# A change to a kernel

A Trainium2 kernel in Tile for eight cores. Each change is traced through the code before it is run; then its result is given, and at the end why.

## The inputs

From the reference program:

~~~python
kernel_name = 'mk_xattn_seq_d2_seqx_r4_44d6f7'
~~~

The reference program's inputs, by name, type and shape, before any split over the cores:

~~~text
x: bfloat16 [2, 512, 320]
ctx_768: bfloat16 [2, 1024, 192]
L0_xattn_Wq: bfloat16 [320, 320]
L0_xattn_Wk: bfloat16 [192, 320]
L0_xattn_Wv: bfloat16 [192, 320]
L0_xattn_Wq_ca: bfloat16 [4, 320]
L0_xattn_Wk_ca: bfloat16 [192, 320]
L0_xattn_Wv_ca: bfloat16 [192, 320]
L0_xattn_Wout: bfloat16 [320, 320]
L0_xattn_b_out: bfloat16 [320]
L1_xattn_n1_g: bfloat16 [320]
L1_xattn_n1_b: bfloat16 [320]
L1_xattn_q1: bfloat16 [320, 320]
L1_xattn_k1: bfloat16 [320, 320]
L1_xattn_v1: bfloat16 [320, 320]
L1_xattn_o1_w: bfloat16 [320, 320]
L1_xattn_o1_b: bfloat16 [320]
L1_xattn_n2_g: bfloat16 [320]
L1_xattn_n2_b: bfloat16 [320]
L1_xattn_q2: bfloat16 [320, 320]
L1_xattn_k2: bfloat16 [192, 320]
L1_xattn_v2: bfloat16 [192, 320]
L1_xattn_o2_w: bfloat16 [320, 320]
L1_xattn_o2_b: bfloat16 [320]
L1_xattn_n3_g: bfloat16 [320]
L1_xattn_n3_b: bfloat16 [320]
L1_xattn_ff_w1: bfloat16 [320, 2560]
L1_xattn_ff_b1: bfloat16 [2560]
L1_xattn_ff_w2: bfloat16 [1280, 320]
L1_xattn_ff_b2: bfloat16 [320]
~~~

## The kernel

This version passes the check below. Lines that stand in the diff are not repeated here, as marked.

~~~python
import numpy as np
import ml_dtypes
from concourse import bass, mybir
from concourse.kernels.custom_comms.operand import DstId, remote_transfer
from concourse.libnrt import (
    PhysicalAddress,
    get_dma_mask_from_physical,
    logical_to_physical_core_id,
)
BF = mybir.dt.bfloat16
F32 = mybir.dt.float32
ACT = mybir.ActivationFunctionType
ALU = mybir.AluOpType
POOL = mybir.EngineType.Pool
EPS = 1e-5
CW = 51
def input_shard_spec():
    return {}
def _phys(node4):
    return [logical_to_physical_core_id(lg, node4, trn_type="TRN2") for lg in range(128)]
def _bf(a):
    return np.ascontiguousarray(np.asarray(a, np.float32).astype(ml_dtypes.bfloat16))
def _ap(base, *dims):
    return bass.AP(base.tensor, base.offset, [base.ap[0], *[list(d) for d in dims]])
def kernel(tc, ins, outs):
    nc = tc.nc
    out = outs[0]
    V, A, PE, G, SP = nc.vector, nc.scalar, nc.tensor, nc.gpsimd, nc.sync
    I = {k: v for k, v in ins.items()}
    W0 = lambda n: I["L0_xattn_" + n]
    W1 = lambda n: I["L1_xattn_" + n]
    idx = np.linspace(0, 191, 512).astype(np.int64)
    gat = np.zeros((4, CW, 128), np.float32)
    for q in range(4):
        for r in range(128):
            gat[q, idx[128 * q + r] - 47 * q, r] = 1.0
    msk = np.zeros((128, 4), np.float32)
    for p in range(128):
        msk[p, (p // 16) % 4] = 1.0
    c_gat = nc.inline_tensor(_bf(gat.reshape(4 * CW, 128)), "c_gat")
    c_id = nc.inline_tensor(_bf(np.eye(128)), "c_id")
    msk2 = np.zeros((128, 6), np.float32)
    msk2[:, 0:4] = msk
    for p in range(80):
        msk2[p, 4 + p // 40] = 1.0
    c_msk = nc.inline_tensor(_bf(msk2), "c_msk")
    pid = SP.partition_id()
    batch = pid // 4
    quad = pid % 4
    from contextlib import ExitStack
    with ExitStack() as st:
        wp = st.enter_context(tc.sbuf_pool(name="wp", bufs=1))
        kp = st.enter_context(tc.sbuf_pool(name="kp", bufs=2))
        pp = st.enter_context(tc.sbuf_pool(name="pp", bufs=4))
        psS = st.enter_context(tc.psum_pool(name="psS", bufs=2))
        psO = st.enter_context(tc.psum_pool(name="psO", bufs=2))
        psM = st.enter_context(tc.psum_pool(name="psM", bufs=2))
        def wt(name, shape, dt=BF):
# ... lines 59 to 117 stand in the diff
        SP.dma_start(out=w1[64:65, 2, :], in_=W1("ff_b1")[:].unsqueeze(0))
# ... lines 119 to 134 stand in the diff
        G.memset(cva[:, :, 40:41], 1.0)
        vs = [wt("vs%d" % h, [64, 10, 33]) for h in range(2)]
        ks = [wt("ks%d" % h, [128, 64, 3]) for h in range(2)]
# ... lines 138 to 154 stand in the diff
        def peers(arm, dests, per):
            ph = _phys(arm.node_id_4 & 1)
            lg = arm.logical % 128
            base = lg - lg % 8
            me = ph[lg]
            taken, res = 0, []
            for d in dests:
                pd = ph[base + d]
                free = get_dma_mask_from_physical(me, pd) & ~taken
                es = [e for e in range(16) if free >> e & 1][:per]
                assert len(es) == per
                m = sum(1 << e for e in es)
                taken |= m
# ... lines 168 to 188 stand in the diff
                [(dst, m)] = peers(arm, [0], 8)
                cc.remote_dma_fused([
                    remote_transfer(dst_ids=[dst], dma_engine_mask=m, remote_sem=cc.sems[2 + h].sem,
                                    src=ypay[h][:], dst=ybuf[64 * h : 64 * h + 64, r, :])
                ])
                if r == 0:
                    cc.wait_inc(cc.sems[2 + h], 64, acquire=[ybuf[:]])
        def M(shape, dt=F32, name="M"):
            return psM.tile(shape, dt, name="M")
        def dup(base, n, step=160, cnt=64):
            return _ap(base, (step, 2), (1, cnt))
# ... lines 200 to 237 stand in the diff
            for c in range(4):
                PE.transpose(ps[:, c * 128 : (c + 1) * 128], xb[:, c, 80 * t : 80 * t + 80], ident[:])
            if t % 2 == 0:
                A.copy(out=xbT[:, t, :], in_=ps[:])
            else:
                V.tensor_copy(out=xbT[:, t, :], in_=ps[:])
        ps = M([80, 4, CW])
        for t in range(4):
# ... lines 246 to 251 stand in the diff
            S = psS.tile([128, 2, 512], F32, name="S")
            for c in range(2):
                for t in range(4):
                    mm(S[:, c, t * 2 * CW : (t + 1) * 2 * CW], xbT[:, t, (2 * g + c) * 128 : (2 * g + c + 1) * 128],
                       qc[:, t].rearrange("p i q -> p (i q)"), True, True)
            P = pp.tile([128, 2, 8 * CW], BF, name="Pc")
            A.activation(P[:], S[:, :, 0 : 8 * CW], ACT.Exp, scale=S40)
            for c in range(2):
                for hd in range(8):
# ... lines 261 to 316 stand in the diff
            if extra is not None:
                mm(ps[:], extra[0], extra[1], False, False)
            for c, n in KC:
                mm(ps[:], OT[0:n, c, :], w[0:n, c, :], False, c == 2)
            x = wt("%s%d" % (name, h), [64, 320], F32)
            V.tensor_tensor(out=x[:], in0=ps[:], in1=resid, op=ALU.add)
            return x
        def lnorm(x, s, h):
            bs = kp.tile([64, 6], F32, name="bs")
            V.bn_stats(out=bs[:], in_=x[:])
            ag = kp.tile([64, 2], F32, name="ag")
            V.bn_aggr(out=ag[:], in_=bs[:])
            ve = kp.tile([64, 1], F32, name="ve")
            V.tensor_scalar(out=ve[:], in0=ag[:, 1:2], scalar1=EPS, scalar2=None, op0=ALU.add)
            rs = kp.tile([64, 1], F32, name="rs")
            G.tensor_tensor(out=rs[:], in0=ve[:], in1=nhalf[:], op=ALU.pow)
            z = kp.tile([64, 320], BF, name="z")
            V.tensor_scalar(out=z[:], in0=x[:], scalar1=ag[:, 0:1], scalar2=rs[:], op0=ALU.subtract, op1=ALU.mult)
            ps = M([128, 3, 64], BF)
            for c, n in KC:
                PE.transpose(ps[0:n, c, :], z[:, c * 128 : c * 128 + n], ident[0:64, 0:64])
            for c, n in KC:
# ... lines 339 to 359 stand in the diff
            for u in range(2):
                for j in range(2):
                    mm(S[:, j, u * 256 : (u + 1) * 256], kfn(64 * j, u),
                       qb[64 * j : 64 * j + 64, u].rearrange("p s q -> p (s q)"), True, True)
            P = pp.tile([128, 2, 512], BF, name="P")
            A.activation(P[:], S[:], ACT.Exp, scale=0.25)
            for j in range(2):
                for u in range(2):
                    for s in range(2):
                        o = u * 256 + s * 128
                        p = 4 * u + 2 * j + s
                        mm(O[:, p, :], P[:, j, o : o + 128], vfn(p), first and j == 0 and u == 0 and s == 0, last,
# ... lines 372 to 399 stand in the diff
            for c, n in KC:
                PE.transpose(ps[0:n, c, 0:CW], hs[:, c * 128 : c * 128 + n], ident[0:CW, 0:CW])
            V.tensor_copy(out=t[:, 0:2, :], in_=ps[:, 0:2, 0:CW])
# ... lines 403 to 410 stand in the diff
                mm(ps[:, t, :], wq[0:n, c, 80 * t : 80 * t + 80], caT[0:n, c, :], c == 0, c == 2)
        q2c = bd("q2c", ps[:], CW)
        k2cT = wt("k2cT", [80, 4, 4])
        tok = [_ap(ctxT[:, k, 4 * 128 + 127 : 4 * 128 + 128], (128, 4)) for k in range(2)]
        ps = M([80, 4, 4])
        for t in range(4):
            for k in range(2):
                mm(ps[:, t, :], wkca[:, k, 80 * t : 80 * t + 80], tok[k], k == 0, k == 1)
        V.tensor_copy(out=k2cT[:], in_=ps[:])
        ps = M([4, 320])
        for k in range(2):
            mm(ps[:], tok[k], wvca[:, k, :], k == 0, k == 1)
        V.tensor_copy(out=cva[:, :, 0:40], in_=ps[:].rearrange("p (h d) -> p h d", h=8))
        S = psS.tile([128, 2, 512], F32, name="S")
        for t in range(4):
            mm(S[0:4, 0, t * 2 * CW : (t + 1) * 2 * CW], k2cT[:, t, :], q2c[:, t].rearrange("p i q -> p (i q)"), True, True)
        P2 = wt("P2", [4, 8 * CW])
        A.activation(P2[:], S[0:4, 0, 0 : 8 * CW], ACT.Exp, scale=S40)
        O2 = psM.tile([CW, 8, 41], F32, name="M")
        for hd in range(8):
            mm(O2[:, hd, :], P2[:, hd * CW : (hd + 1) * CW], cva[:, hd, :], hd == 0, True, skip_group_check=True)
        ca2T = caTr(norm_ca(O2, "cahs2"), "ca2T")
        ps = M([CW, 320])
        for c, n in KC:
# ... lines 435 to 451 stand in the diff
            V.tensor_copy(out=vs[h][:, :, 0:32], in_=ps[:].rearrange("p (t d) -> p t d", t=10))
            send_kv(h)
# ... lines 454 to 480 stand in the diff
            l1_tail(O1[qh], QB1[qh], [kself(kh, c) for c in range(2)], [vself(kh, c) for c in range(2)], last)
        selfpart(0, 0, True, False)
        selfpart(1, 0, True, False)
        selfpart(0, 1, False, True)
        def chainB(h):
            OT = o_norm(O1[h], 10, 16, h)
            x2 = o_proj(OT, o1, o1b, None, X1[h][:], "x2", h)
            hs = lnorm(x2, 1, h)
            return x2, qbd(qkT(q2, hs))
        X2, QB2 = [None, None], [None, None]
        X2[0], QB2[0] = chainB(0)
        selfpart(1, 1, False, True)
# ... lines 493 to 502 stand in the diff
                for c in range(4 * g, 4 * g + 4):
                    l1_main(O, QB2[h], kx(c), vx(c), c == 0, False)
                cs = range(4 * g, 4 * g + 4)
                l1_tail(O, QB2[h], [kx(c) for c in cs], [vx(c) for c in cs], g == 1)
            return O
        def chainC(h, O):
            OT = o_norm(O, 10, 16, h)
            x3 = o_proj(OT, o2, o2b, None, X2[h][:], "x3", h)
            hs = lnorm(x3, 2, h)
            return x3, hs
        def ffproj(hs, off):
            ps = psS.tile([128, 2, 512], F32, name="S")
            f = ps[:].rearrange("p a b -> p (a b)")
            for u in range(10):
                for c, n in ((0, 128), (1, 128), (2, 65)):
                    mm(f[:, u * 64 : (u + 1) * 64], w1[0:n, c, off + u * 128 : off + (u + 1) * 128], hs[0:n, c, :], c == 0, c == 2)
            return f
        Oc = cross(0)
        x3, hs3 = chainC(0, Oc)
        X3, H3 = [x3, None], [hs3, None]
        Oc = cross(1)
        X3[1], H3[1] = chainC(1, Oc)
        for h in range(2):
            fg = ffproj(H3[h], 1280)
            ge = kp.tile([128, 640], BF, name="ge")
            A.activation(ge[:], fg[:, 0:640], ACT.Gelu)
            fa = ffproj(H3[h], 0)
            pr = kp.tile([128, 640], BF, name="pr")
            V.tensor_tensor(out=pr[:], in0=fa[:, 0:640], in1=ge[:], op=ALU.mult)
            ps = M([64, 320])
            mm(ps[:], ones[0:1, :], fb2[:], True, False)
            for u in range(10):
                mm(ps[:], pr[:, u * 64 : (u + 1) * 64], w2[:, u, :], False, u == 9)
            V.tensor_tensor(out=ypay[h][:, 0:320], in0=ps[:], in1=X3[h][:], op=ALU.add)
            send_y(h)
            SP.dma_start(out=out[:].flatten_outer_dims().rearrange("(r a p) f -> a p r f", r=8, a=2)[h],
                         in_=ybuf[64 * h : 64 * h + 64, :, 0:320])
        cc.wait_inc(cc.sems[4], passed.remote_sem_inc(), acquire=[ybuf[:]])
~~~

## The check

Each version is built for the chip and then run in the instruction-level simulator with its race detector on. The run must end, and the outputs must be finite and agree with the reference within bounds. A version can fail by a data race, a semaphore race, a deadlock, NaN or inf, wrong values, a read of memory that it has not written, or a refusal by the build. The simulator fills memory that was never written with NaN and refuses most reads of bytes that still belong to an earlier tile. Tile gives a tile its slot at its first write; tiles of one tag take their slots in the order in which the code first writes them, while other ready work may be reordered; a deadlock over slots is found when the kernel is built.

## Change 1, to the kernel above

~~~diff
--- before.py
+++ after.py
@@ -59,59 +59,66 @@
             return wp.tile(shape, dt, name=name)
         xf = I["x"][:].flatten_outer_dims()
         cf = I["ctx_768"][:].flatten_outer_dims()
+        ident = wt("ident", [128, 128])
+        A.dma_start(out=ident[:], in_=c_id[:, :])
+        apid = A.partition_id()
+        aquad = apid % 4
+        xb = wt("xb", [128, 4, 320])
+        SP.dma_start(out=xb[:], in_=xf[bass.ds(batch * 512, 512), :].rearrange("(c p) d -> p c d", p=128))
         ctx = wt("ctx", [128, 8, 192])
         SP.dma_start(out=ctx[:], in_=cf[bass.ds(batch * 1024, 1024), :].rearrange("(p c) d -> p c d", p=128))
-        xo = wt("xo", [128, 320])
-        SP.dma_start(out=xo[:], in_=xf[bass.ds(pid * 128, 128), :])
-        xb = wt("xb", [128, 4, 320])
-        SP.dma_start(out=xb[:, :, 0:320], in_=xf[bass.ds(batch * 512, 512), :].rearrange("(c p) d -> p c d", p=128))
         cat = wt("cat", [4, CW])
         SP.dma_start(out=cat[:], in_=cf[bass.ds(batch * 1024 + 1020, 4), bass.ds(quad * 47, CW)])
-        gt = wt("gt", [CW, 128])
-        SP.dma_start(out=gt[:], in_=c_gat[bass.ds(quad * CW, CW), :])
-        xr = wt("xr", [64, 2, 320])
-        SP.dma_start(out=xr[:], in_=xf[bass.ds(pid * 128, 128), :].rearrange("(h p) d -> p h d", p=64))
-        ident = wt("ident", [128, 128])
-        A.dma_start(out=ident[:], in_=c_id[:, :])
+        wqca = wt("wqca", [4, 320])
+        A.dma_start(out=wqca[:], in_=W0("Wq_ca")[:])
         mask = wt("mask", [128, 6])
         A.dma_start(out=mask[:], in_=c_msk[:, :])
+        def slc(name, src, p, k):
+            t = wt(name, [p, k, 80])
+            A.dma_start(out=t[:], in_=src[:, bass.ds(aquad * 80, 80)].rearrange("(c p) n -> p c n", p=p))
+            return t
+        wks = slc("wks", W0("Wk"), 96, 2)
+        wqs = slc("wqs", W0("Wq"), 80, 4)
+        wvs = slc("wvs", W0("Wv"), 96, 2)
+        wkp = wt("wkp", [96, 2, 2, 64])
+        wqp = wt("wqp", [80, 4, 2, 64])
+        G.memset(wkp[:], 0.0)
+        G.memset(wqp[:], 0.0)
         def ld192(eng, name, src, pad=0):
             t = wt(name, [96, 2, 320 + pad])
             eng.dma_start(out=t[:, :, 0:320], in_=src[:].rearrange("(c p) n -> p c n", p=96))
-            if pad:
-                V.memset(t[:, :, 320:], 0.0)
             return t
-        def ld320(eng, name, src, n=320, pad=0, rows=128):
+        def ld320(eng, name, src, n=320, pad=0):
             t = wt(name, [128, 3, n + pad])
             eng.dma_start(out=t[:, 0:2, 0:n], in_=src[0:256, :].rearrange("(c p) n -> p c n", p=128))
             eng.dma_start(out=t[0:64, 2, 0:n], in_=src[256:320, :])
-            if pad:
-                V.memset(t[:, :, n:], 0.0)
             return t
         def ldrow(eng, name, src, n=320):
             t = wt(name, [1, n])
             eng.dma_start(out=t[:], in_=src[:].unsqueeze(0))
             return t
-        wk = ld192(A, "wk", W0("Wk"))
-        wq = ld320(A, "wq", W0("Wq"))
-        wqca = wt("wqca", [4, 320])
-        A.dma_start(out=wqca[:, 0:320], in_=W0("Wq_ca")[:])
-        wv = ld192(A, "wv", W0("Wv"))
+        wq = ld320(SP, "wq", W0("Wq"))
         wkca = ld192(SP, "wkca", W0("Wk_ca"))
         wvca = ld192(SP, "wvca", W0("Wv_ca"))
         wout = ld320(SP, "wout", W0("Wout"))
+        gt = wt("gt", [CW, 128])
+        SP.dma_start(out=gt[:], in_=c_gat[bass.ds(quad * CW, CW), :])
         b_out = ldrow(SP, "b_out", W0("b_out"))
+        xr = wt("xr", [64, 2, 320])
+        SP.dma_start(out=xr[:], in_=xf[bass.ds(pid * 128, 128), :].rearrange("(h p) d -> p h d", p=64))
+        ctxo = wt("ctxo", [128, 2, 192])
+        SP.dma_start(out=ctxo[:], in_=cf[bass.ds(batch * 1024 + quad * 256, 256), :].rearrange("(p c) d -> p c d", p=128))
+        k2 = ld192(SP, "k2", W1("k2"), 64)
+        v2 = ld192(SP, "v2", W1("v2"))
         lnv = wt("lnv", [6, 320])
         for i, n in enumerate(("n1_g", "n1_b", "n2_g", "n2_b", "n3_g", "n3_b")):
             SP.dma_start(out=lnv[i : i + 1, :], in_=W1(n)[:].unsqueeze(0))
-        q1 = ld320(SP, "q1", W1("q1"))
-        k1 = ld320(SP, "k1", W1("k1"))
+        k1 = ld320(SP, "k1", W1("k1"), pad=64)
         v1 = ld320(SP, "v1", W1("v1"))
-        k2 = ld192(SP, "k2", W1("k2"))
-        v2 = ld192(SP, "v2", W1("v2"))
+        q1 = ld320(SP, "q1", W1("q1"), pad=64)
         o1 = ld320(SP, "o1", W1("o1_w"))
         o1b = ldrow(SP, "o1b", W1("o1_b"))
-        q2 = ld320(SP, "q2", W1("q2"))
+        q2 = ld320(SP, "q2", W1("q2"), pad=64)
         o2 = ld320(SP, "o2", W1("o2_w"))
         o2b = ldrow(SP, "o2b", W1("o2_b"))
         w1 = ld320(SP, "w1", W1("ff_w1"), 2560)
@@ -119,16 +126,24 @@
         w2 = wt("w2", [128, 10, 320])
         SP.dma_start(out=w2[:], in_=W1("ff_w2")[:].rearrange("(c p) n -> p c n", p=128))
         fb2 = ldrow(SP, "fb2", W1("ff_b2"))
+        def dup_tail(w):
+            kn = w.shape[1]
+            if kn == 2:
+                G.tensor_copy(out=w[:, :, 320:384], in_=w[:, :, 256:320])
+            else:
+                G.tensor_copy(out=w[:, 0:2, 320:384], in_=w[:, 0:2, 256:320])
+                G.tensor_copy(out=w[0:64, 2, 320:384], in_=w[0:64, 2, 256:320])
         ones = wt("ones", [1, 64])
         G.memset(ones[:], 1.0)
-        lall = wt("lall", [128, 80], F32)
-        G.memset(lall[:], 1.0)
+        rall = wt("rall", [128, 64], F32)
+        G.memset(rall[:], 1.0)
         nhalf = wt("nhalf", [64, 1], F32)
         G.memset(nhalf[:], -0.5)
-        v0a = wt("v0a", [128, 8, 4, 81])
-        G.memset(v0a[:, :, :, 80:81], 1.0)
-        v2a = wt("v2a", [128, 8, 10, 33])
-        G.memset(v2a[:, :, :, 32:33], 1.0)
+        v0a = wt("v0a", [128, 8, 2, 41])
+        G.memset(v0a[:, :, :, 40:41], 1.0)
+        v2o = wt("v2o", [128, 2, 10, 33])
+        G.memset(v2o[:, :, :, 32:33], 1.0)
+        k2o = wt("k2o", [128, 3, 256])
         xa = wt("xa", [128, 4, 8, 41])
         G.memset(xa[:, :, :, 40:41], 1.0)
         cva = wt("cva", [4, 8, 41])
@@ -138,17 +153,23 @@
         hT = [[wt("hT%d_%d" % (s, h), [128, 3, 64]) for h in range(2)] for s in range(3)]
         for h in range(2):
             G.memset(vs[h][:, :, 32:33], 1.0)
-            G.memset(ks[h][64:128, :, 2:3], 0.0)
             G.memset(hT[2][h][64:65, 2, :], 1.0)
         ypay = [wt("ypay%d" % h, [64, 324]) for h in range(2)]
         for h in range(2):
             G.memset(ypay[h][:, 320:324], 0.0)
-        kall = wt("kall", [128, 2, 4, 192])
-        vall = wt("vall", [128, 2, 2, 330])
+        kall = [wt("kall%d" % h, [128, 4, 192]) for h in range(2)]
+        vall = [wt("vall%d" % h, [128, 2, 330]) for h in range(2)]
+        orv = [wt("orv%d" % h, [64, 4, 80]) for h in range(2)]
+        k2r = wt("k2r", [128, 4, 768])
+        v2r = wt("v2r", [128, 4, 660])
         ybuf = wt("ybuf", [128, 8, 324])
         G.memset(ybuf[:], 0.0)
         cc = st.enter_context(
-            tc.collective(replica_groups=[list(range(8))], shared_outs=[kall[:], vall[:], ybuf[:]], sems=5)
+            tc.collective(
+                replica_groups=[list(range(8))],
+                shared_outs=[t[:] for t in (*kall, *vall, *orv, k2r, v2r, ybuf)],
+                sems=8,
+            )
         )
         same = _phys(0) == _phys(1)
         narm = 128 if same else 512
@@ -168,21 +189,36 @@
                 res.append((DstId(rid=arm.pa.rid, pnc=PhysicalAddress.from_phys(pd).pnc), m))
             return res
         passed = cc.remote_sem_update_broadcast(cc.sems[4]).ins
-        def send_kv(h):
+        def flat(t):
+            return t.rearrange("p a b -> p (a b)") if len(t.shape) == 3 else t
+        def send_group(sem, per, build, acquire):
             for arm in tc.SwitchCoreId([POOL], n=narm):
                 r = arm.logical % 8
                 tr = []
-                for (dst, m) in peers(arm, range(r - r % 4, r - r % 4 + 4), 4):
+                lo = r - r % 4
+                for d, (dst, m) in enumerate(peers(arm, range(lo, lo + 4), 4)):
                     es = [e for e in range(16) if m >> e & 1]
-                    mk, mv = (1 << es[0]) | (1 << es[1]), (1 << es[2]) | (1 << es[3])
-                    tr.append(remote_transfer(dst_ids=[dst], dma_engine_mask=mk, remote_sem=cc.sems[h].sem,
-                                              src=ks[h][:].rearrange("p a b -> p (a b)"), dst=kall[:, h, r % 4, :]))
-                    hb = 64 * (r % 2)
-                    tr.append(remote_transfer(dst_ids=[dst], dma_engine_mask=mv, remote_sem=cc.sems[h].sem,
-                                              src=vs[h][:].rearrange("p a b -> p (a b)"),
-                                              dst=vall[hb : hb + 64, h, (r % 4) // 2, :]))
+                    pieces = build(r % 4, d)
+                    n = 4 // len(pieces)
+                    for i, (src, to) in enumerate(pieces):
+                        mk = sum(1 << e for e in es[n * i : n * i + n])
+                        tr.append(remote_transfer(dst_ids=[dst], dma_engine_mask=mk, remote_sem=cc.sems[sem].sem,
+                                                  src=src, dst=to))
                 cc.remote_dma_fused(tr)
-            cc.wait_inc(cc.sems[h], 16, acquire=[kall[:], vall[:]])
+            cc.wait_inc(cc.sems[sem], 16, acquire=acquire)
+        def send_kv(h):
+            def build(r, d):
+                hb = 64 * (r % 2)
+                return [(flat(ks[h][:]), kall[h][:, r, :]), (flat(vs[h][:]), vall[h][hb : hb + 64, r // 2, :])]
+            send_group(h, 2, build, [kall[h][:], vall[h][:]])
+        def send_o(h):
+            def build(r, d):
+                return [(on0[h][64 * (d % 2) : 64 * (d % 2) + 64, d // 2, :], orv[h][:, r, :])]
+            send_group(5 + h, 4, build, [orv[h][:]])
+        def send_k2():
+            def build(r, d):
+                return [(flat(k2o[:]), k2r[:, r, :]), (v2o[:].rearrange("p c t d -> p (c t d)"), v2r[:, r, :])]
+            send_group(7, 2, build, [k2r[:], v2r[:]])
         def send_y(h):
             for arm in tc.SwitchCoreId([POOL], n=narm):
                 r = arm.logical % 8
@@ -200,38 +236,22 @@
         def mm(o, l, r, start, stop, **kw):
             return PE.matmul(o, lhsT=l, rhs=r, start=start, stop=stop, **kw)
         nl = [0]
-        def norm_l(src, p):
-            n = src.shape[1]
-            V.tensor_copy(out=lall[0:p, nl[0] : nl[0] + n], in_=src)
+        def rcp(src, p):
+            n = int(np.prod(src.shape[1:]))
+            r = rall[0:p, nl[0] : nl[0] + n]
             nl[0] += n
-        ctxT = wt("ctxT", [96, 2, 1024])
-        for k in range(2):
-            for hf in range(2):
-                ps = M([96, 512], BF)
-                for c in range(4):
-                    PE.transpose(ps[:, c * 128 : (c + 1) * 128], ctx[:, hf * 4 + c, 96 * k : 96 * k + 96], ident[:])
-                if k == 0:
-                    V.tensor_copy(out=ctxT[:, k, hf * 512 : hf * 512 + 512], in_=ps[:])
-                else:
-                    A.copy(out=ctxT[:, k, hf * 512 : hf * 512 + 512], in_=ps[:])
-        xoT = wt("xoT", [128, 3, 128])
-        ps = M([128, 3, 128], BF)
-        for c in range(3):
-            n = 128 if c < 2 else 64
-            PE.transpose(ps[0:n, c, :], xo[:, c * 128 : c * 128 + n], ident[:])
-        V.tensor_copy(out=xoT[:, 0:2, :], in_=ps[:, 0:2, :])
-        V.tensor_copy(out=xoT[0:64, 2, :], in_=ps[0:64, 2, :])
+            if len(src.shape) == 3:
+                r = r.rearrange("p (a b) -> p a b", a=src.shape[1])
+            V.reciprocal(out=r, in_=src)
+            return r
         KC = ((0, 128), (1, 128), (2, 64))
         def bd(name, ps, n):
             t = wt(name, [80, 4, 2, n])
             for i in range(2):
                 V.tensor_scalar(out=t[:, :, i, :], in0=ps, scalar1=mask[0:80, 4 + i : 5 + i], scalar2=None, op0=ALU.mult)
             return t
-        ps = M([80, 4, 128])
-        for t in range(4):
-            for c, n in KC:
-                mm(ps[:, t, :], wq[0:n, c, 80 * t : 80 * t + 80], xoT[0:n, c, :], c == 0, c == 2)
-        q0 = [bd("q0_%d" % h, ps[:, :, 64 * h : 64 * h + 64], 64) for h in range(2)]
+        V.tensor_copy(out=wkp[:, :, :, 0:40], in_=wks[:].rearrange("p c (h d) -> p c h d", h=2))
+        V.tensor_copy(out=wqp[:, :, :, 0:40], in_=wqs[:].rearrange("p c (h d) -> p c h d", h=2))
         xbT = wt("xbT", [80, 4, 512])
         for t in range(4):
             ps = M([80, 512], BF)
@@ -246,6 +266,35 @@
             mm(ps[:, t, :], wqca[:, 80 * t : 80 * t + 80], cat[:], True, True)
         qc = bd("qc", ps[:], CW)
         G.tensor_copy(out=xa[:, :, :, 0:40], in_=xb[:].rearrange("p c (h d) -> p c h d", h=8))
+        ctxT = wt("ctxT", [96, 2, 1024])
+        def ctx_tr(hf):
+            for k in range(2):
+                ps = M([96, 512], BF)
+                for c in range(4):
+                    PE.transpose(ps[:, c * 128 : (c + 1) * 128], ctx[:, hf * 4 + c, 96 * k : 96 * k + 96], ident[:])
+                if k == 0:
+                    V.tensor_copy(out=ctxT[:, k, hf * 512 : hf * 512 + 512], in_=ps[:])
+                else:
+                    A.copy(out=ctxT[:, k, hf * 512 : hf * 512 + 512], in_=ps[:])
+        ctx_tr(0)
+        q0T = wt("q0T", [128, 512])
+        ps = M([128, 512])
+        for t in range(4):
+            mm(ps[:], wqp[:, t].rearrange("p h d -> p (h d)"), xbT[:, t, :], t == 0, t == 3)
+        V.tensor_copy(out=q0T[:], in_=ps[:])
+        k0T = wt("k0T", [128, 1024])
+        def k0proj(hf):
+            ps = M([128, 512])
+            for k in range(2):
+                mm(ps[:], wkp[:, k].rearrange("p h d -> p (h d)"), ctxT[:, k, hf * 512 : hf * 512 + 512], k == 0, k == 1)
+            V.tensor_copy(out=k0T[:, hf * 512 : hf * 512 + 512], in_=ps[:])
+        def v0proj(hf):
+            ps = M([128, 4, 80])
+            for c in range(4):
+                for k in range(2):
+                    mm(ps[:, c, :], ctxT[:, k, (hf * 4 + c) * 128 : (hf * 4 + c + 1) * 128], wvs[:, k, :], k == 0, k == 1)
+            V.tensor_copy(out=v0a[:, 4 * hf : 4 * hf + 4, :, 0:40], in_=ps[:].rearrange("p c (h d) -> p c h d", h=2))
+        k0proj(0)
         S40 = 40.0**-0.5
         Oca = psO.tile([CW, 8, 41], F32, name="O")
         for g in range(2):
@@ -261,56 +310,51 @@
                     mm(Oca[:, hd, :], P[:, c, hd * CW : (hd + 1) * CW], xa[:, 2 * g + c, hd, :],
                        g == 0 and c == 0 and hd == 0, g == 1 and c == 1, skip_group_check=True)
         def norm_ca(O, name):
-            rc = wt(name + "r", [CW, 8], F32)
-            V.reciprocal(out=rc[:], in_=O[:, :, 40])
+            rc = rcp(O[:, :, 40], CW)
             hs = wt(name, [CW, 320])
             V.tensor_tensor(out=hs[:].rearrange("p (h d) -> p h d", h=8), in0=O[:, :, 0:40],
-                            in1=rc[:].unsqueeze(2).to_broadcast([CW, 8, 40]), op=ALU.mult)
-            norm_l(O[:, :, 40], CW)
+                            in1=rc.unsqueeze(2).to_broadcast([CW, 8, 40]), op=ALU.mult)
             return hs
-        k0T = wt("k0T", [80, 4, 1024])
-        def k0proj(t):
-            for hf in range(2):
-                ps = M([80, 512])
-                for k in range(2):
-                    mm(ps[:], wk[:, k, 80 * t : 80 * t + 80], ctxT[:, k, hf * 512 : hf * 512 + 512], k == 0, k == 1)
-                V.tensor_copy(out=k0T[:, t, hf * 512 : hf * 512 + 512], in_=ps[:])
-        def vproj(c, w, dst, np_, d):
-            ps = M([128, 320])
-            for k in range(2):
-                mm(ps[:], ctxT[:, k, c * 128 : (c + 1) * 128], w[:, k, :], k == 0, k == 1)
-            V.tensor_copy(out=dst[:, c, :, 0 : 2 * d], in_=ps[:].rearrange("p (t d) -> p t d", t=np_))
         O0 = [None, None]
-        def l0_group(h, t, first, last):
+        on0 = [wt("on0_%d" % h, [128, 2, 80]) for h in range(2)]
+        q0v = q0T[:].rearrange("p (r h q) -> p r h q", r=4, h=2)
+        def l0_group(h, g):
             S = psS.tile([128, 2, 512], F32, name="S")
-            for c in range(8):
-                mm(S[:, c // 4, (c % 4) * 128 : (c % 4 + 1) * 128], k0T[:, t, c * 128 : (c + 1) * 128],
-                   q0[h][:, t].rearrange("p i q -> p (i q)"), True, True)
+            for c in range(2):
+                for hd in range(2):
+                    mm(S[:, hd, c * 256 : (c + 1) * 256], k0T[64 * hd : 64 * hd + 40, (2 * g + c) * 128 : (2 * g + c + 1) * 128],
+                       q0v[64 * hd : 64 * hd + 40, :, h, :], True, True)
             P = pp.tile([128, 2, 512], BF, name="P")
             A.activation(P[:], S[:], ACT.Exp, scale=S40)
             if O0[h] is None:
-                O0[h] = psO.tile([128, 4, 81], F32, name="O")
-            for c in range(8):
-                n = 128 if c < 4 else 127
-                mm(O0[h][:, t, :], P[0:n, c // 4, (c % 4) * 128 : (c % 4 + 1) * 128], v0a[0:n, c, t, :],
-                   first and c == 0, last and c == 7, skip_group_check=True)
+                O0[h] = psO.tile([128, 2, 2, 41], F32, name="O")
+            n = 128 if g < 2 else 127
+            for c in range(2):
+                for b in range(2):
+                    for hd in range(2):
+                        mm(O0[h][:, b, hd, :], P[0:n, hd, c * 256 + b * 128 : c * 256 + b * 128 + 128], v0a[0:n, 2 * g + c, hd, :],
+                           g == 0 and c == 0 and b == 0 and hd == 0, g == 3 and c == 1, skip_group_check=True)
+        def l0_done(h):
+            rc = rcp(O0[h][:, :, :, 40], 128)
+            V.tensor_tensor(out=on0[h][:].rearrange("p b (h d) -> p b h d", h=2), in0=O0[h][:, :, :, 0:40],
+                            in1=rc.unsqueeze(3).to_broadcast([128, 2, 2, 40]), op=ALU.mult)
+            send_o(h)
+        def tr64(src, dt=BF):
+            ps = M([128, 3, 64], BF)
+            for c, n in KC:
+                PE.transpose(ps[0:n, c, :], src[:, c * 128 : c * 128 + n], ident[0:64, 0:64])
+            OT = kp.tile([128, 3, 64], BF, name="OT")
+            V.tensor_copy(out=OT[:, 0:2, :], in_=ps[:, 0:2, :])
+            V.tensor_copy(out=OT[0:64, 2, :], in_=ps[0:64, 2, :])
+            return OT
         def o_norm(O, npair, d, h):
-            rc = kp.tile([128, npair], F32, name="rc")
-            V.reciprocal(out=rc[:], in_=O[:, :, 2 * d])
+            rc = rcp(O[:, :, 2 * d], 128)
             On = kp.tile([64, npair, 2, d], BF, name="On")
             for i in range(2):
                 sl = slice(64 * i, 64 * i + 64)
                 V.tensor_tensor(out=On[:, :, i, :], in0=O[sl, :, i * d : (i + 1) * d],
                                 in1=rc[sl].unsqueeze(2).to_broadcast([64, npair, d]), op=ALU.mult)
-            norm_l(O[:, :, 2 * d], 128)
-            ps = M([128, 3, 64], BF)
-            Of = On[:].rearrange("p t i d -> p (t i d)")
-            for c, n in KC:
-                PE.transpose(ps[0:n, c, :], Of[:, c * 128 : c * 128 + n], ident[0:64, 0:64])
-            OT = kp.tile([128, 3, 64], BF, name="OT")
-            V.tensor_copy(out=OT[:, 0:2, :], in_=ps[:, 0:2, :])
-            V.tensor_copy(out=OT[0:64, 2, :], in_=ps[0:64, 2, :])
-            return OT
+            return tr64(On[:].rearrange("p t i d -> p (t i d)"))
         def o_proj(OT, w, brow, extra, resid, name, h):
             ps = M([64, 320])
             mm(ps[:], ones[0:1, :], brow[:], True, False)
@@ -339,21 +383,17 @@
                 V.tensor_scalar(out=hT[s][h][0:n, c, :], in0=ps[0:n, c, :], scalar1=lnT[0:n, c, 2 * s : 2 * s + 1],
                                 scalar2=lnT[0:n, c, 2 * s + 1 : 2 * s + 2], op0=ALU.mult, op1=ALU.add)
             return hT[s][h]
-        def wcols(w, n, c, u):
-            return w[0:n, c, 128 * u : min(128 * u + 128, 320)]
         def qkT(w, hs):
             ps = M([128, 3, 64])
             for u in range(3):
-                m = 128 if u < 2 else 64
                 for c, n in KC:
-                    mm(ps[0:m, u, :], wcols(w, n, c, u), hs[0:n, c, :], c == 0, c == 2)
+                    mm(ps[:, u, :], w[0:n, c, 128 * u : 128 * u + 128], hs[0:n, c, :], c == 0, c == 2)
             return ps
         def qbd(ps):
             qb = kp.tile([128, 3, 4, 64], BF, name="qb")
             for u in range(3):
-                m = 128 if u < 2 else 64
-                V.tensor_tensor(out=qb[0:m, u], in0=ps[0:m, u, :].unsqueeze(1).to_broadcast([m, 4, 64]),
-                                in1=mask[0:m, 0:4].unsqueeze(2).to_broadcast([m, 4, 64]), op=ALU.mult)
+                V.tensor_tensor(out=qb[:, u], in0=ps[:, u, :].unsqueeze(1).to_broadcast([128, 4, 64]),
+                                in1=mask[:, 0:4].unsqueeze(2).to_broadcast([128, 4, 64]), op=ALU.mult)
             return qb
         def l1_main(O, qb, kfn, vfn, first, last):
             S = psS.tile([128, 2, 512], F32, name="S")
@@ -372,28 +412,23 @@
                            skip_group_check=True)
         def l1_tail(O, qb, kfns, vfns, last):
             n = len(kfns)
+            w = 256 * (n // 2)
             S = psS.tile([128, 2, 512], F32, name="S")
             for c in range(n):
-                mm(S[:, c // 2, (c % 2) * 256 : (c % 2) * 256 + 256], kfns[c](0, 2),
-                   qb[0:64, 2].rearrange("p s q -> p (s q)"), True, True)
+                b = 64 * (c % 2)
+                mm(S[:, c % 2, (c // 2) * 256 : (c // 2) * 256 + 256], kfns[c](b, 2),
+                   qb[b : b + 64, 2].rearrange("p s q -> p (s q)"), True, True)
             P = pp.tile([128, 2, 512], BF, name="P")
-            nb = (n + 1) // 2
-            A.activation(P[:, 0:nb], S[:, 0:nb], ACT.Exp, scale=0.25)
+            A.activation(P[:, :, 0:w], S[:, :, 0:w], ACT.Exp, scale=0.25)
             for c in range(n):
                 for s in range(2):
-                    mm(O[:, 8 + s, :], P[:, c // 2, (c % 2) * 256 + s * 128 : (c % 2) * 256 + s * 128 + 128],
-                       vfns[c](8 + s), False, last and c == n - 1, skip_group_check=True)
-        lnT = wt("lnT", [128, 3, 6], F32)
-        ps = M([128, 3, 6], BF)
-        for c, n in KC:
-            PE.transpose(ps[0:n, c, :], lnv[:, c * 128 : c * 128 + n], ident[0:6, 0:6])
-        V.tensor_copy(out=lnT[:, 0:2, :], in_=ps[:, 0:2, :])
-        V.tensor_copy(out=lnT[0:64, 2, :], in_=ps[0:64, 2, :])
-        k0proj(0)
-        l0_group_args = []
-        for c in range(8):
-            vproj(c, wv, v0a, 4, 40)
-        l0_group(0, 0, True, False)
+                    o = (c // 2) * 256 + s * 128
+                    mm(O[:, 8 + s, :], P[:, c % 2, o : o + 128], vfns[c](8 + s), False, last and c == n - 1,
+                       skip_group_check=True)
+        v0proj(0)
+        l0_group(0, 0)
+        ctx_tr(1)
+        k0proj(1)
         def caTr(hs, name):
             t = wt(name, [128, 3, CW])
             ps = M([128, 3, 64], BF)
@@ -403,8 +438,8 @@
             V.tensor_copy(out=t[0:64, 2, :], in_=ps[0:64, 2, 0:CW])
             return t
         caT = caTr(norm_ca(Oca, "cahs1"), "caT")
-        k0proj(1)
-        l0_group(0, 1, False, False)
+        l0_group(0, 1)
+        v0proj(1)
         ps = M([80, 4, CW])
         for t in range(4):
             for c, n in KC:
@@ -435,17 +470,41 @@
             mm(ps[:], ca2T[0:n, c, :], wout[0:n, c, :], c == 0, c == 2)
         caW = wt("caW", [CW, 320])
         V.tensor_copy(out=caW[:], in_=ps[:])
-        k0proj(2)
-        l0_group(0, 2, False, False)
-        k0proj(3)
-        l0_group(0, 3, False, True)
+        l0_group(0, 2)
+        l0_group(0, 3)
+        l0_done(0)
+        dup_tail(k2)
+        ctoT = wt("ctoT", [96, 2, 256])
+        ps = M([96, 2, 256], BF)
+        for k in range(2):
+            for c in range(2):
+                PE.transpose(ps[:, k, c * 128 : c * 128 + 128], ctxo[:, c, 96 * k : 96 * k + 96], ident[:])
+        V.tensor_copy(out=ctoT[:], in_=ps[:])
+        for us in ((0, 1), (2,)):
+            ps = M([128, 2, 256])
+            for i, u in enumerate(us):
+                for k in range(2):
+                    mm(ps[:, i, :], k2[:, k, 128 * u : 128 * u + 128], ctoT[:, k, :], k == 0, k == 1)
+            V.tensor_copy(out=k2o[:, us[0] : us[-1] + 1, :], in_=ps[:, 0 : len(us), :])
+        for c in range(2):
+            ps = M([128, 320])
+            for k in range(2):
+                mm(ps[:], ctoT[:, k, c * 128 : (c + 1) * 128], v2[:, k, :], k == 0, k == 1)
+            V.tensor_copy(out=v2o[:, c, :, 0:32], in_=ps[:].rearrange("p (t d) -> p t d", t=10))
+        lnT = wt("lnT", [128, 3, 6], F32)
+        ps = M([128, 3, 6], BF)
+        for c, n in KC:
+            PE.transpose(ps[0:n, c, :], lnv[:, c * 128 : c * 128 + n], ident[0:6, 0:6])
+        V.tensor_copy(out=lnT[:, 0:2, :], in_=ps[:, 0:2, :])
+        V.tensor_copy(out=lnT[0:64, 2, :], in_=ps[0:64, 2, :])
+        for w in (k1, q1, q2):
+            dup_tail(w)
         def chainA(h):
-            OT = o_norm(O0[h], 4, 40, h)
+            OT = tr64(flat(orv[h][:]))
             x1 = o_proj(OT, wout, b_out, (gt[:, 64 * h : 64 * h + 64], caW[:]), xr[:, h, :], "x1", h)
             hs = lnorm(x1, 0, h)
             pk = qkT(k1, hs)
-            V.tensor_copy(out=ks[h][:, :, 0:2].rearrange("p q u -> p u q"), in_=pk[:, 0:2, :])
-            V.tensor_copy(out=ks[h][0:64, :, 2], in_=pk[0:64, 2, :])
+            V.tensor_copy(out=ks[h][:].rearrange("p q u -> p u q"), in_=pk[:])
             ps = M([64, 320])
             for c, n in KC:
                 mm(ps[:], hs[0:n, c, :], v1[0:n, c, :], c == 0, c == 2)
@@ -454,27 +513,19 @@
             qb = qbd(qkT(q1, hs))
             return x1, qb
         X1, QB1 = [None, None], [None, None]
+        for g in range(4):
+            l0_group(1, g)
+        l0_done(1)
         X1[0], QB1[0] = chainA(0)
-        for t in range(4):
-            l0_group(1, t, t == 0, t == 3)
         X1[1], QB1[1] = chainA(1)
-        k2T = wt("k2T", [128, 3, 1024])
-        for u in range(3):
-            m = 128 if u < 2 else 64
-            for hf in range(2):
-                ps = M([128, 512])
-                for k in range(2):
-                    mm(ps[0:m, :], wcols(k2, 96, k, u), ctxT[:, k, hf * 512 : hf * 512 + 512], k == 0, k == 1)
-                V.tensor_copy(out=k2T[0:m, u, hf * 512 : hf * 512 + 512], in_=ps[0:m, :])
-        for c in range(8):
-            vproj(c, v2, v2a, 10, 16)
+        send_k2()
         O1 = [psO.tile([128, 10, 33], F32, name="O") for _ in range(2)]
         def kself(kh, c):
             def f(base, u):
-                return _ap(kall[base : base + 64, kh, 2 * c, u : u + 1], (3, 128))
+                return _ap(kall[kh][base : base + 64, 2 * c, u : u + 1], (3, 128))
             return f
         def vself(kh, c):
-            return lambda p: vall[:, kh, c, p * 33 : (p + 1) * 33]
+            return lambda p: vall[kh][:, c, p * 33 : (p + 1) * 33]
         def selfpart(qh, kh, first, last):
             for c in range(2):
                 l1_main(O1[qh], QB1[qh], kself(kh, c), vself(kh, c), first and c == 0, False)
@@ -493,10 +544,10 @@
         X2[1], QB2[1] = chainB(1)
         def kx(c):
             def f(base, u):
-                return k2T[base : base + 64, u, c * 128 : (c + 1) * 128]
+                return k2r[base : base + 64, c // 2, u * 256 + (c % 2) * 128 : u * 256 + (c % 2) * 128 + 128]
             return f
         def vx(c):
-            return lambda p: v2a[:, c, p, :]
+            return lambda p: v2r[:, c // 2, (c % 2) * 330 + p * 33 : (c % 2) * 330 + (p + 1) * 33]
         def cross(h):
             O = psO.tile([128, 10, 33], F32, name="O")
             for g in range(2):
~~~

### Trace

1. The diff, hunk by hunk.
 - Loads: `xo`, `wk`, `wv` go. `slc` adds `wks`, `wqs`, `wvs` on the ACT queue with `aquad`. `wkp`, `wqp`, `ctxo` are new, and `k2`, `k1`, `q1`, `q2` get 64 extra columns.
 - `dup_tail`; `lall` becomes `rall` [128,64]; `v0a` shrinks; `v2o`, `k2o` are new.
 - The `ks` memset goes. `kall`, `vall` split per half; `orv`, `k2r`, `v2r` join the shared outputs; sems go from 5 to 8.
 - `send_group` with `send_kv`, `send_o`, `send_k2` on sems 0/1, 5/6, 7.
 - `rcp` replaces `norm_l`. Layer 0 projects two heads for 512 queries. `ctx_tr`, `k0proj`, `v0proj` are split by half.
 - `l0_group(h, g)`, `l0_done`, `tr64`; `qkT`, `qbd`, `l1_tail` use 128 partitions.
 - The order of the middle part, `chainA`, and `kself`, `vself`, `kx`, `vx` change.

2. Loads. `src[:, bass.ds(aquad * 80, 80)].rearrange("(c p) n -> p c n", p=p)` gives c=2 for 192 rows at p=96 and c=4 for 320 at p=80, matching tiles [96,2,80] and [80,4,80]. The DMAs go out on ACT and the index comes from `A.partition_id()`, so the register belongs to the issuing engine. The pad memsets are gone, so who writes columns 320:384? `dup_tail` does: for kn=2 all 96 rows; for kn=3 chunks 0 and 1 whole and rows 0:64 of chunk 2. `qkT` reads `w[0:n, c, ...]` with n=64 at c=2, so nothing unwritten is read. `dup_tail(k2)` stands before the `k2o` products and the `(k1, q1, q2)` loop before `chainA`. GpSimd touches only SBUF here.

3. Removed names include `xo`, `xoT`, `wk`, `wv`, `q0`, `k2T`, `v2a`, `wcols`, `lall`, `norm_l`, `vproj`. Remaining lines use `wq` (q2c) and `wout`, both still loaded. `lnT` is assigned before the first `chainA`, the first caller of `lnorm`. No dangling name is found.

4. Layer 0 projections. `wkp` is zeroed by GpSimd, then columns 0:40 of each head are written. `q0T` sums t=0..3 of `wqp[:, t]` [80,128] against `xbT[:, t, :]` [80,512]; row 80c+p of `Wq` meets feature 80t+p. The output is 512 fp32, one bank. `k0proj(hf)` needs `ctx_tr(hf)`: 0 precedes `k0proj(0)`, and `ctx_tr(1)` precedes `k0proj(1)`, `v0proj(1)` and the `tok` reads at column 639. `v0proj` writes chunks 4hf..4hf+3 from [128,4,80], viewed [128,4,2,40]; column 40 is the memset one.

5. `l0_group`. For g=0, c=0, hd=1: stationary `k0T[64:104, 0:128]`, moving `q0v[64:104, :, h, :]` of 4×64=256 elements, output `S[:, 1, 0:256]`. Rows 64..103 fit a row tile at 64. Do two row tiles write one bank? hd selects the bank (2 KiB each in [128,2,512] F32), so row tile 0 writes bank 0 and row tile 64 bank 1. That satisfies the Trainium skill's PSUM page, where different row tiles may not access one bank together. The moving operand has two free dims against a flat output of 256. Would a builder check refuse that? The counts agree and the pattern is two step/count pairs; the Trainium skill does not say that the shapes must match. This remains a small risk.

6. Accumulation. `O0` is [128,2,2,41] F32, 656 bytes, one bank. Only g=c=b=hd=0 starts; it clears the bank's bits, then the other three column groups overwrite on first contact and add later, as the PSUM page describes. n=127 for g≥2 covers chunks 4..7, whose partition 127 holds rows 1020..1023: the same exclusion as before (`c < 4` gave 128). Correct.

7. `rcp` capacity. `norm_ca` twice: 8+8=16. `l0_done` twice: 4+4, reaching 24. `o_norm` in chainB and chainC, two halves each: 4×10=40, reaching 64. The last slice is 54:64 of `rall` [128,64], an exact fit. In `l0_done` r is viewed [128,2,2], and the multiply has one PSUM input, `O0`.

8. Exchange of O. Column index in `q0v` is r*128+h*64+q, so P columns c*256+b*128.. hold r=2b, 2b+1. `on0[h][64 * (d % 2) : ..., d // 2, :]` is therefore destination d's 64 queries. It lands in `orv[h][:, r, :]` [64,80] with r the sender, and flattening gives feature 80r+40hd+d, the original head order that `wout` expects.

9. Semaphore counts. `send_kv`: two pieces, n=2 engines each, four senders: 4×2×2=16, the old arithmetic. `send_o`: one piece, n=4: 4×4=16. `send_k2`: 16. `send_y` has 8 senders × 8 engines = 64, confirming one count per engine. `per` is unused, and `peers(..., 4)` is fixed, 4×4=16 engines. Indices 0..7 fit `sems=8`; each index takes one kind of increment, so two streams cannot fill one wait.

10. Could a remote write hit a local one? `orv`, `k2r`, `v2r`, `kall`, `vall` have no local writer; each is read only after the wait that names it in `acquire`. `ybuf` keeps its memset ahead of the collective. The sources `on0`, `k2o`, `v2o`, `ks`, `vs` are not rewritten after sending.

11. Could Pool waits form a cycle? Pool meets sem 5, then `dup_tail`, sem 6, `lnorm` work, sem 0, 1, 7. Each wait needs only the same send on four cores, and that send depends on work written earlier. Every core runs the same program, so none is circular.

12. Slots of "O": Oca, O0[0], O0[1], O1[0], O1[1], then cross. O0[1] needs Oca's slot, freed after `norm_ca(Oca)`, which is written before `l0_group(1, 0)`. O1[0] needs O0[0], last read in `l0_done(0)`; O1[1] needs O0[1], read in `l0_done(1)`. "M" tiles are copied out soon after filling; banks are 4+2+2=8 as before.

13. Layer 1 tails. Columns 256:384 hold 256:320 twice, so partitions 64:128 of u=2 repeat 0:64, and `mask` has period 64. The `ks` copy [128,3,64] now writes every byte the removed memset covered. In `l1_tail`, c selects b=64*(c%2) and bank c%2, again one row tile per bank. n=2: w=256, both halves written then read; n=4: w=512, c=2,3 at 256:512. P offsets match S.

14. Cross keys. `ctxo` row is 2p+c, column c*128+p in `ctoT`; `v2o[:, c]` uses the same columns, so K and V permute together. `kx(5)`: sender 2, offset u*256+128 ≤ 640, ending at 768. `vx(5)`: 330+33p, ending at 660. `kself`: offset 2c*192+u, step 3, count 128, at most 767. Column 32 of `v2o` is one by memset. All in bounds.

15. Space. The additions `k2r` 6144, `v2r` 5280, `ctxo`, `k2o`, `v2o` and `orv` stand against the removed `k2T` 6144, `v2a` 5280, the larger `k0T` and `v0a`; growth is small.

16. Weighing. No failure was reached. The riskiest new access is the transposed exchange of `on0` into `orv`, closed by `cc.wait_inc(cc.sems[sem], 16, acquire=acquire)` with 4×4 counts, and by the head order in step 8. What remains is the builder's view of the two-dim moving operand and the exact 64-column fit, which holds. The forecast is a pass.

Verdict before the run: it passes the check (chance of passing: 80 in 100).

### Result

The version passed the check.

## Why change 1 passed

A near version read memory that it had not written, or went out of bounds:

~~~text
concourse.bass_interp.WorkerFailure: Worker process crashed during simulation: 1 (exit code 1), 2 (exit code 1), 3 (exit code 1), 4 (exit code 1), 5 (exit code 1), 6 (exit code 1), 7 (exit code 1), 8 (exit code 1)
Worker 1 raised RuntimeError: Attempt to read data for sbuf tensor v0a_203 (id: 42) accessed memory that's partially uninitialized
(The other workers' errors are in this exception's `raised`, and on stderr.)
~~~

From that version to this one:

~~~diff
--- before.py
+++ after.py
@@ -426,6 +426,6 @@
                     mm(O[:, 8 + s, :], P[:, c % 2, o : o + 128], vfns[c](8 + s), False, last and c == n - 1,
                        skip_group_check=True)
+        v0proj(0)
         l0_group(0, 0)
-        v0proj(0)
         ctx_tr(1)
         k0proj(1)
~~~

The place easiest to break is the order of the rewritten layer 0 preparation. `l0_group(0, 0)` multiplies by `v0a[0:n, 2 * g + c, hd, :]`, that is all 41 columns of chunks 0 and 1. Only column 40 is filled early, by `G.memset(v0a[:, :, :, 40:41], 1.0)`. Columns 0:40 come from `v0proj`, whose call with hf=0 writes chunks 0 to 3.

Here `v0proj(0)` stands just before `l0_group(0, 0)`. `v0proj(1)`, which writes chunks 4 to 7, stands before `l0_group(0, 2)`, the first group to read chunk 4. Each read therefore has an earlier write in the code to depend on.

The near version differs only in having `v0proj(0)` after `l0_group(0, 0)`. Its message names `v0a_203` as "partially uninitialized", which fits a tile with its ones column set and its values missing. The rule comes from the check: a version can fail by a read of memory that it has not written. The message names no instruction; the first matmuls on `v0a` are the likely readers, since the moved call is the only difference.

Keys are covered likewise: `k0proj(0)` writes columns 0:512 of `k0T`, and groups 0 and 1 read 0:256 and 256:512.

On a chip. No chip run of this version is shown, and a pass in the simulator leaves that open.

The trace in hindsight. The forecast was right, but no step tested the order that the near run breaks. Step 4 came closest: it gave the writers of `v0a` and ordered `ctx_tr` before the projections, yet did not place `v0proj(0)` before `l0_group(0, 0)`.

Step 11 is false in its premise that Pool waits at each `cc.wait_inc`, which "Each wait needs only the same send on four cores" takes over: `cc.wait_inc` here executes nothing and holds no engine by default; this core's later accesses of the buffers in `acquire` wait.

The recounts of steps 6, 7, 9 and 14 hold: 656 bytes, 64 columns, 16 counts, ends at 768 and 660, and a last index of 767. The pass settles step 5's doubt about the two-dim moving operand for the build. Step 15 formed no total, and its "growth is small" is false: the tiles it names add 16,328 bytes per partition against 21,440 saved, and with the diff's other tiles counted the space still shrinks.

To carry over. When a change splits a projection into halves and moves its calls among the groups that use them, list for each group the chunks it reads and find the earlier call that writes them; a preset ones column does not cover the rest.
